# A change to a kernel

A Trainium2 kernel in Tile for eight cores. Each change is traced through the code before it is run; then its result is given, and at the end why.

## The inputs

From the reference program:

~~~python
kernel_name = 'mk_seq_preln_d1_jaxref_r8_93c2b7'
_drawn_inputs = setup_float32
def setup_float32(seed: int=0):
    np.random.seed(seed)
    _w = jnp.asarray
    def _L0_attn_setup():
        import jax, jax.numpy as jnp
        import numpy as np
        B, T, D = (2, 256, 128)
        H, DH = (16, 64)
        BASE = 10000.0
        def _rotate_half(u):
            u1, u2 = (u[..., :u.shape[-1] // 2], u[..., u.shape[-1] // 2:])
            return jnp.concatenate((-u2, u1), axis=-1)
        def _rope_cos_sin(seq_len, dim, dtype):
            inv_freq = 1.0 / BASE ** (jnp.arange(0, dim, 2, dtype=jnp.float32) / dim)
            t = jnp.arange(seq_len, dtype=jnp.float32)
            freqs = jnp.einsum('i,j->ij', t, inv_freq)
            emb = jnp.concatenate((freqs, freqs), axis=-1)
            return (emb.astype(dtype), jnp.cos(emb).astype(dtype), jnp.sin(emb).astype(dtype))
        key = jax.random.key(0)
        k1, k2, k3 = jax.random.split(key, 3)
        x = jax.random.normal(k1, (B, T, D), dtype=jnp.float32)
        qkv_w = jax.random.normal(k2, (3 * H * DH, D), dtype=jnp.float32) * np.sqrt(2.0 / (3 * H * DH))
        out_w = jax.random.normal(k3, (D, H * DH), dtype=jnp.float32) * np.sqrt(2.0 / D)
        return {'x': x, 'qkv_w': qkv_w, 'out_w': out_w}
    _L0_attn_in = _L0_attn_setup()
    def _L0_ffn_setup():
        import jax, jax.numpy as jnp
        import numpy as np
        CAPACITY_FACTOR = 1.25
        key = jax.random.key(0)
        ks = jax.random.split(key, 6)
        B, S, H, E = (4, 512, 128, 8)
        scale = 1.0 / np.sqrt(H)
        return {'tokens': jax.random.normal(ks[0], (B, S, H), dtype=jnp.float32), 'gate_w': jax.random.normal(ks[1], (E, H), dtype=jnp.float32) * scale, 'w1': jax.random.normal(ks[2], (E, H, H), dtype=jnp.float32) * scale, 'b1': jax.random.normal(ks[3], (E, H), dtype=jnp.float32) * 0.01, 'w2': jax.random.normal(ks[4], (E, H, H), dtype=jnp.float32) * scale, 'b2': jax.random.normal(ks[5], (E, H), dtype=jnp.float32) * 0.01}
    _L0_ffn_in = _L0_ffn_setup()
    _d = {'L0_attn_x': _L0_attn_in['x'], 'L0_attn_qkv_w': _L0_attn_in['qkv_w'], 'L0_attn_out_w': _L0_attn_in['out_w'], 'L0_ffn_gate_w': _L0_ffn_in['gate_w'], 'L0_ffn_w1': _L0_ffn_in['w1'], 'L0_ffn_b1': _L0_ffn_in['b1'], 'L0_ffn_w2': _L0_ffn_in['w2'], 'L0_ffn_b2': _L0_ffn_in['b2']}
    _x0 = _d['L0_attn_x']
    _d['L0_attn_x'] = jax.random.normal(jax.random.fold_in(jax.random.key(0), 1), (2, 1024, 128), dtype=_x0.dtype)
    del _x0
    return _d
def setup_float32(seed=0):
    import zlib
    import numpy as np
    out = dict(_drawn_inputs(seed))
    spreads = {}
    factors = {}
    for name, (base, spread) in spreads.items():
        noise = np.random.default_rng([zlib.crc32(name.encode()), seed]).standard_normal(out[name].shape)
        drawn = base * np.exp(spread * noise) if base else spread * noise
        out[name] = jnp.asarray(drawn.astype(out[name].dtype))
    for name, factor in factors.items():
        out[name] = (out[name] * factor).astype(out[name].dtype)
    return out
def setup_inputs():
    return {k: jnp.asarray(v).astype(jnp.bfloat16) for k, v in setup_float32(0).items()}
~~~

## The kernel

This version passes the check below. Lines that stand in the diff are not repeated here, as marked.

~~~python
import numpy as np
import ml_dtypes
import concourse.bass as bass
import concourse.tile as tile
from concourse import mybir
BF = mybir.dt.bfloat16
F32 = mybir.dt.float32
I32 = mybir.dt.int32
ALU = mybir.AluOpType
ACTF = mybir.ActivationFunctionType
AX = mybir.AxisListType
P = 128
T = 1024
CH = 512
NCH = 2
GROUPS = [list(range(8))]
LIM = 1.0e15
CAP = 320.0
CHUNKS = [(0, 512, 128), (512, 384, 96), (896, 128, 0)]
def input_shard_spec():
    return {
        "L0_attn_x": ("core_a", None, None),
        "L0_attn_out_w": (None, ("core_b", "hbm")),
    }
def _rope_tables():
    dh = 64
    inv = 1.0 / 10000.0 ** (np.arange(0, dh, 2, dtype=np.float32) / dh)
    f = np.outer(np.arange(T, dtype=np.float32), inv).astype(np.float32)
    e = np.concatenate([f, f], axis=1)
    cos, sin = np.cos(e).T, np.sin(e).T
    sin = np.concatenate([-sin[:32], sin[32:]], axis=0)
    cos = np.concatenate([cos, cos], axis=0)
    sin = np.concatenate([sin, sin], axis=0)
    out = np.zeros((NCH, P, 2, CH), np.float32)
    for c in range(NCH):
        out[c, :, 0] = cos[:, c * CH:(c + 1) * CH]
        out[c, :, 1] = sin[:, c * CH:(c + 1) * CH]
    return out.astype(ml_dtypes.bfloat16)
def kernel(tc, ins, outs):
    nc = tc.nc
    x_d = ins["L0_attn_x"]
    w_d = ins["L0_attn_qkv_w"]
    ow_d = ins["L0_attn_out_w"]
    gw_d = ins["L0_ffn_gate_w"]
    out = outs[0]
    cs_d = nc.inline_tensor(_rope_tables(), name="rope_cs")
    sel = np.zeros((8, P, 2), np.float32)
    for r in range(8):
        sel[r, :, r // 4] = 1.0
    sel_d = nc.inline_tensor(sel, name="bsel")
    with tc.sbuf_pool(name="const", bufs=1) as cp, tc.sbuf_pool(name="work", bufs=1) as wp, \
            tc.psum_pool(name="ps", bufs=1) as pp:
        def big(name, dt=F32):
            return pp.tile([P, 2, CH] if dt == F32 else [P, 2048], dt, name=name, tag="S", bufs=3)
        xr = cp.tile([P, 8, P], BF, name="xr")
        nc.sync.dma_start(out=xr[:, 0:4], in_=x_d[0, 0:512].rearrange("(t p) d -> p t d", p=P))
        hg_s = nc.scalar.snap(nc.scalar.partition_id() % 4)
        wt = cp.tile([P, 3, 256], BF, name="wt")
        nc.scalar.dma_start(out=wt[:], in_=w_d.rearrange("(s g p h) d -> g p s (h d)", s=3, g=4, p=P, h=2)[bass.ds(hg_s, 1)].rearrange("g p s e -> p (g s) e"))
        cs = cp.tile([P, NCH, 2, CH], BF, name="cs")
        nc.sync.dma_start(out=cs[:, 0], in_=cs_d[0])
        nc.sync.dma_start(out=xr[:, 4:8], in_=x_d[0, 512:1024].rearrange("(t p) d -> p t d", p=P))
        pid_y = nc.sync.partition_id()
        hg_y = nc.sync.snap(pid_y % 4)
        pid_y = nc.sync.snap(pid_y)
        ow = cp.tile([P, 256], BF, name="ow")
        nc.sync.dma_start(out=ow[:], in_=ow_d[:, :])
        nc.sync.dma_start(out=cs[:, 1], in_=cs_d[1])
        gw = cp.tile([8, P], BF, name="gw")
        nc.sync.dma_start(out=gw[:], in_=gw_d[:, :])
        bs = cp.tile([P, 2], F32, name="bs")
        nc.sync.dma_start(out=bs[:], in_=sel_d[bass.ds(pid_y, 1)].rearrange("o p t -> p (o t)"))
        xo = []
        for k, (q0, n, m) in enumerate(CHUNKS[:2]):
# ... lines 75 to 122 stand in the diff
            for i in range(4):
# ... lines 124 to 158 stand in the diff
            o, i = va[c][:, :, :, 0:64], ps[:].rearrange("p i (h d) -> p i h d", h=4)
            if c == 0:
# ... lines 161 to 233 stand in the diff
        xg = []
        def outproj(k):
            q0, n, m = CHUNKS[k]
            m_ = m or P
            ps = [pp.tile([P, 2, 136], F32, name=f"op{k}{b}", tag="S", bufs=3) for b in range(2 if m else 1)]
            for i in range(4 if m else 1):
                o = ps[i // 2][0:m_, i % 2]
                for p in range(2):
                    lt = OT[p][k][:, i * m_:(i + 1) * m_]
                    nc.tensor.matmul(o[:, :], lt, oT[:, p, 0:136], start=(p == 0), stop=False, skip_group_check=True)
                    nc.tensor.matmul(o[:, 128:136], lt, oT[:, p, 136:144], start=False, stop=(p == 1), skip_group_check=True)
            if m:
                for b, e in enumerate((nc.scalar.copy, nc.vector.tensor_copy)):
                    e(snd[k][:, 2 * b:2 * b + 2, 0:64].bitcast(BF), ps[b][0:m_, :, 0:128])
                    e(snd[k][:, 2 * b:2 * b + 2, 64:72], ps[b][0:m_, :, 128:136])
                nc.gpsimd.tensor_copy(snd[k][:, 4:8], snd[k][:, 0:4])
                pat = dict(rearrange="R P S F -> S P R F")
                src = snd[k][:]
# ... lines 252 to 259 stand in the diff
                inc = cc.remote_dma_broadcast_einops(rx[k][:], src, remote_sem=cc.sems[0], **pat)
                cc.wait_inc(cc.sems[0], inc, acquire=[rx[k][:]])
        x1 = [cp.tile([m, P], BF, name=f"x1{k}") for k, (q0, n, m) in enumerate(CHUNKS[:2])]
        allx = [cp.tile([m, 8, P], BF, name=f"allx{k}") for k, (q0, n, m) in enumerate(CHUNKS[:2])]
        oh = [cp.tile([m, 8], BF, name=f"oh{k}") for k, (q0, n, m) in enumerate(CHUNKS[:2])]
        hv = nc.vector.snap((nc.vector.partition_id() // 4) * 4)
        def top2(dst, lg, tg, m):
            m8 = wp.tile([m, 8], F32, name=f"m8{tg}")
            nc.vector.max(m8[:], lg)
            nc.vector.tensor_scalar(dst, lg, m8[:, 1:2], None, ALU.is_ge)
        def finish(k):
            q0, n, m = CHUNKS[k]
            xp = big(f"xp{k}")
            nc.tensor.matmul(xp[0:m, 0, 0:P], idb[0:m, 0:m], xo[k][:], start=True, stop=False)
            for r in range(8):
                nc.tensor.matmul(xp[0:m, 0, 0:P], idm[0:m, r // 4, 0:m], rx[k][:, r, 0:64].bitcast(BF), start=False, stop=(r == 7))
            nc.vector.tensor_copy(x1[k][:], xp[0:m, 0, 0:P])
            with tc.collective(replica_groups=GROUPS, shared_outs=[allx[k][:]], sems=1) as cc:
                inc = cc.remote_dma_broadcast_einops(allx[k][:], x1[k][:], remote_sem=cc.sems[0], repeat="R P F -> S P R F")
                cc.wait_inc(cc.sems[0], inc, acquire=[allx[k][:]])
            for b in range(2):
                nc.sync.dma_start(out=out[b, q0:q0 + n].rearrange("(g p) d -> p g d", p=m), in_=allx[k][:, 4 * b:4 * b + 4])
            lg = wp.tile([m, 8], F32, name=f"lg{k}")
# ... lines 283 to 328 stand in the diff
            xoT = wp.tile([P, P], BF, name=f"xoT{tg}")
            nc.vector.tensor_copy(xoT[:, 0:m], tp[:, 0:m])
            ps = big(f"xgp{tg}")
            for i in range(2):
                nc.tensor.matmul(ps[0:m, 0, 0:8], xoT[:, 0:m], gT[:, i], start=(i == 0), stop=(i == 1))
# ... lines 334 to 348 stand in the diff
            m = CHUNKS[k][2]
            nc.tensor.matmul(cps[0:1, 0, 0:8], ones[0:m, 0:1], oh[k][:], start=(k == 0), stop=(k == 1))
        cnt = cp.tile([1, 8], F32, name="cnt")
        nc.vector.tensor_copy(cnt[:], cps[0:1, 0, 0:8])
        cnta = cp.tile([1, 8, 8], F32, name="cnta")
# ... lines 354 to 361 stand in the diff
        xp = big("xpl")
        for b in range(2):
            nc.tensor.matmul(xp[:, 0, b * P:(b + 1) * P], idb[:], xlast[:, 4 * b], start=True, stop=False)
            for r in range(4):
                nc.tensor.matmul(xp[:, 0, b * P:(b + 1) * P], idb[:], rx[2][:, 4 * b + r, 0:64].bitcast(BF), start=False, stop=(r == 3))
        xl1 = cp.tile([P, 2, P], BF, name="xl1")
        nc.scalar.copy(xl1[:], xp[:, 0, 0:256].rearrange("p (b d) -> p b d", b=2))
# ... lines 369 to 386 stand in the diff
        nc.vector.tensor_scalar(redo[:], tmn[:], 0.0, None, ALU.is_lt)
~~~

## The check

Each version is built for the chip and then run in the instruction-level simulator with its race detector on. The run must end, and the outputs must be finite and agree with the reference within bounds. A version can fail by a data race, a semaphore race, a deadlock, NaN or inf, wrong values, a read of memory that it has not written, or a refusal by the build. The simulator fills memory that was never written with NaN and refuses most reads of bytes that still belong to an earlier tile. Tile gives a tile its slot at its first write; tiles of one tag take their slots in the order in which the code first writes them, while other ready work may be reordered; a deadlock over slots is found when the kernel is built. The race detector takes semaphore waits and drains, with what follows from them, as order. Queue order serves between TensorE's matmuls and transposes, except in the row-tile case below; on another engine it does not order a compute instruction's write after an earlier compute instruction's read, whatever the distance. It also counts as data races, when nothing orders them, two engines on one PSUM bank and 32-partition quadrant, reads included; two matmuls from different row tiles of one tiling mode into one bank and quadrant; and two Pool instructions in which different Q7 cores both read or both write the same 16 partitions, the cores being counted from each operand's start partition. A wait on an engine's compute instruction covers its earlier compute instructions. Most reads of SBUF or PSUM bytes last written under another tensor's name are refused, padding included.

## Change 1, to the kernel above

~~~diff
--- before.py
+++ after.py
@@ -75,48 +75,48 @@
             t = cp.tile([m, P], BF, name=f"xo{k}")
             nc.sync.dma_start(out=t[:], in_=x_d[0, q0:q0 + n].rearrange("(g p) d -> g p d", p=m)[bass.ds(hg_y, 1)].rearrange("g p d -> p (g d)"))
             xo.append(t)
+        nc.scalar.preload_act_table_set("natural_log_exp_and_others")
+        idb = cp.tile([P, P], BF, name="idb")
+        nc.gpsimd.memset(idb[:], 1.0)
+        nc.gpsimd.affine_select(out=idb[:], in_=idb[:], pattern=[[1, P]], compare_op=ALU.is_equal, fill=0.0, base=0, channel_multiplier=-1)
         wz = cp.tile([P, CH], BF, name="wz")
         nc.vector.memset(wz[:].bitcast(F32), 0.0)
         epst = cp.tile([P, 1], F32, name="epst")
         nc.vector.memset(epst[:], 1e-5)
-        lnd = cp.tile([P, 1], F32, name="lnd")
-        nc.scalar.activation(lnd[:], epst[:], ACTF.Ln)
-        idb = cp.tile([P, P], BF, name="idb")
-        nc.gpsimd.memset(idb[:], 1.0)
-        nc.gpsimd.affine_select(out=idb[:], in_=idb[:], pattern=[[1, P]], compare_op=ALU.is_equal, fill=0.0, base=0, channel_multiplier=-1)
+        idr = cp.tile([P, P], BF, name="idr")
+        iv, rv_ = idb[:].rearrange("p (g u c) -> p g u c", u=2, c=16), idr[:].rearrange("p (g u c) -> p g u c", u=2, c=16)
+        nc.vector.tensor_copy(rv_[:, :, 0], iv[:, :, 1])
+        nc.vector.tensor_copy(rv_[:, :, 1], iv[:, :, 0])
         wrm = big("wrm")
         for i in range(6):
             nc.tensor.matmul(wrm[:, 0], wz[:, 0:P], wz[:], start=True, stop=True)
-        qz = [[cp.tile([P, 2, CH], BF, name=f"qz{p}{c}") for c in range(NCH)] for p in range(2)]
+        qm = [[cp.tile([P, 2, CH], BF, name=f"qm{p}{c}") for c in range(NCH)] for p in range(2)]
         kt = [[cp.tile([P, CH], BF, name=f"kt{p}{c}") for c in range(NCH)] for p in range(2)]
         va = [cp.tile([P, 4, 4, 65], BF, name=f"va{c}") for c in range(NCH)]
-        for c in range(NCH):
-            for p in range(2):
-                e = nc.vector if c == 0 else nc.gpsimd
-                e.memset(qz[p][c][64:128, 0, :].bitcast(F32), 0.0)
-                e.memset(qz[p][c][0:64, 1, :].bitcast(F32), 0.0)
-        for c in range(NCH):
-            nc.gpsimd.memset(va[c][:, :, :, 64:65], 1.0)
         ones = cp.tile([P, 2], BF, name="ones")
-        nc.gpsimd.memset(ones[:, 0:1], 1.0)
-        nc.gpsimd.memset(ones[:, 1:2], -1.0)
         idm = cp.tile([P, 2, P], BF, name="idm")
-        wps = big("wps", BF)
-        for i in range(6):
-            nc.tensor.transpose(wps[:, i * P:(i + 1) * P], wt[:, i // 2, (i % 2) * P:(i % 2 + 1) * P], idb[:])
+        rcs = cp.tile([P, 3, 16], F32, name="rcs")
+        nc.gpsimd.memset(rcs[:], 1.0)
         wT = cp.tile([P, 3, 256], BF, name="wT")
-        nc.scalar.copy(wT[:, 0:2].rearrange("d s (p h) -> d s h p", h=2), wps[:, 0:512].rearrange("d (s h p) -> d s h p", s=2, h=2))
-        nc.scalar.copy(wT[:, 2:3].rearrange("d s (p h) -> d s h p", h=2), wps[:, 512:768].rearrange("d (s h p) -> d s h p", s=1, h=2))
         wR = cp.tile([P, 2, 256], BF, name="wR")
-        src = wT[:, 0:2, :].rearrange("d s (h u c) -> d (s h) u c", u=2, c=32)
-        dst = wR[:].rearrange("d s (h u c) -> d (s h) u c", u=2, c=32)
-        nc.gpsimd.tensor_copy(dst[:, :, 0, :], src[:, :, 1, :])
-        nc.gpsimd.tensor_copy(dst[:, :, 1, :], src[:, :, 0, :])
+        def weights():
+            wps = big("wps", BF)
+            wrp = big("wrp")
+            for i in range(4):
+                nc.tensor.transpose(wps[:, i * P:(i + 1) * P], wt[:, i // 2, (i % 2) * P:(i % 2 + 1) * P], idb[:])
+            for i in range(4):
+                nc.tensor.matmul(wrp[:, 0, i * P:(i + 1) * P], wt[:, i // 2, (i % 2) * P:(i % 2 + 1) * P], idr[:], start=True, stop=True)
+            for i in range(4, 6):
+                nc.tensor.transpose(wps[:, 1024 + (i - 4) * P:1024 + (i - 3) * P], wt[:, i // 2, (i % 2) * P:(i % 2 + 1) * P], idb[:])
+            nc.scalar.copy(wT[:, 0:2].rearrange("d s (p h) -> d s h p", h=2), wps[:, 0:512].rearrange("d (s h p) -> d s h p", s=2, h=2))
+            nc.vector.tensor_copy(wR[:].rearrange("d s (p h) -> d s h p", h=2), wrp[:, 0].rearrange("d (s h p) -> d s h p", s=2, h=2))
+            nc.scalar.copy(wT[:, 2:3].rearrange("d s (p h) -> d s h p", h=2), wps[:, 1024:1280].rearrange("d (s h p) -> d s h p", s=1, h=2))
         xT = [cp.tile([P, CH], BF, name=f"xT{c}") for c in range(NCH)]
         def norm(c):
             st = wp.tile([P, 4, 6], F32, name=f"st{c}")
             mv = wp.tile([P, 4, 2], F32, name=f"mv{c}")
             rs = wp.tile([P, 4], F32, name=f"rs{c}")
+            nm = wp.tile([P, 4], F32, name=f"nm{c}")
             xl = wp.tile([P, 4, P], BF, name=f"xl{c}")
             for i in range(4):
                 nc.vector.bn_stats(st[:, i], xr[:, 4 * c + i])
@@ -124,35 +124,31 @@
                 nc.vector.bn_aggr(mv[:, i], st[:, i])
             nc.scalar.activation(rs[:], mv[:, :, 1], ACTF.Ln, bias=epst[:])
             nc.scalar.activation(rs[:], rs[:], ACTF.Exp, scale=-0.5)
+            if c == 0:
+                nc.vector.scalar_tensor_tensor(nm[:], mv[:, :, 0], -1.0, rs[:], ALU.mult, ALU.mult)
             tp = big(f"tp{c}", BF)
-            for i in range(4):
-                e = nc.vector if (i % 2 == 0 and c == 0) else nc.gpsimd
-                e.tensor_scalar(xl[:, i], xr[:, 4 * c + i], mv[:, i, 0:1], rs[:, i:i + 1], ALU.subtract, ALU.mult)
+            for i in (0, 2, 1, 3):
+                if c == 0 and i >= 2:
+                    nc.scalar.activation(xl[:, i], xr[:, 4 * c + i], ACTF.Identity, bias=nm[:, i:i + 1], scale=rs[:, i:i + 1])
+                else:
+                    e = nc.vector if c == 0 else nc.gpsimd
+                    e.tensor_scalar(xl[:, i], xr[:, 4 * c + i], mv[:, i, 0:1], rs[:, i:i + 1], ALU.subtract, ALU.mult)
                 nc.tensor.transpose(tp[:, i * P:(i + 1) * P], xl[:, i], idb[:])
-            if c == 0:
-                nc.scalar.copy(xT[c][:], tp[:, 0:CH])
-            else:
-                nc.vector.tensor_copy(xT[c][:], tp[:, 0:CH])
-        def qk(c, p):
-            for s in (1, 0):
-                ps = big(f"pj{c}{p}{s}")
-                nc.tensor.matmul(ps[:, 0], wT[:, s, p * P:(p + 1) * P], xT[c][:], start=True, stop=True)
-                nc.tensor.matmul(ps[:, 1], wR[:, s, p * P:(p + 1) * P], xT[c][:], start=True, stop=True)
-                m = wp.tile([P, 2, CH], BF, name=f"m{c}{p}{s}", tag="m", bufs=4)
-                if c == 0 and p == 0 and s == 1:
-                    r = wp.tile([P, 2, CH], BF, name="rawk")
-                    nc.scalar.copy(r[:], ps[:])
-                    nc.gpsimd.tensor_tensor(m[:, 0], r[:, 0], cs[:, c, 0], ALU.mult)
-                    nc.vector.tensor_tensor(m[:, 1], r[:, 1], cs[:, c, 1], ALU.mult)
-                else:
-                    nc.vector.tensor_tensor(m[:], ps[:], cs[:, c], ALU.mult)
-                e = nc.vector if c == 0 and p == 0 else nc.gpsimd
-                if s == 0:
-                    e.tensor_tensor(qz[p][c][0:64, 0], m[0:64, 0], m[0:64, 1], ALU.add)
-                    e.tensor_tensor(qz[p][c][64:128, 1], m[64:128, 0], m[64:128, 1], ALU.add)
-                else:
-                    e.tensor_tensor(kt[p][c][:], m[:, 0], m[:, 1], ALU.add)
+            nc.vector.tensor_copy(xT[c][:], tp[:, 0:CH])
+        def proj(c, p, s):
+            ps = big(f"pj{c}{p}{s}")
+            nc.tensor.matmul(ps[:, 0], wT[:, s, p * P:(p + 1) * P], xT[c][:], start=True, stop=True)
+            nc.tensor.matmul(ps[:, 1], wR[:, s, p * P:(p + 1) * P], xT[c][:], start=True, stop=True)
+            m = qm[p][c] if s == 0 else wp.tile([P, 2, CH], BF, name=f"m{c}{p}", tag="m", bufs=2)
+            src = ps
+            if c == 0 and s == 0:
+                src = wp.tile([P, 2, CH], BF, name=f"raw{c}{p}", tag="raw", bufs=2)
+                nc.scalar.copy(src[:], ps[:])
+            nc.vector.tensor_tensor(m[:], src[:], cs[:, c], ALU.mult)
+            if s == 1:
+                nc.vector.tensor_tensor(kt[p][c][:], m[:, 0], m[:, 1], ALU.add)
         def vproj(c):
+            nc.gpsimd.memset(va[c][:, :, :, 64:65], 1.0)
             ps = pp.tile([P, 4, 256], F32, name=f"pv{c}", tag="S", bufs=3)
             for i in range(4):
                 nc.tensor.matmul(ps[:, i], xT[c][:, i * P:(i + 1) * P], wT[:, 2], start=True, stop=True)
@@ -161,73 +157,82 @@
                 nc.scalar.copy(o, i)
             else:
                 nc.vector.tensor_copy(o, i)
-        dmx = cp.tile([P, 3, 2, 16], F32, name="dmx")
-        nc.gpsimd.memset(dmx[:], 1.0)
         OT = [[cp.tile([P, n], BF, name=f"OT{p}{k}") for k, (q0, n, m) in enumerate(CHUNKS)] for p in range(2)]
-        def attend(k, heads):
-            q0, n, _ = CHUNKS[k]
-            nt = n // P
-            t0 = q0 // P
-            c, off = q0 // CH, q0 % CH
-            nh = len(heads)
-            tg = f"{k}{heads[0]}"
-            per = 1 if nh * nt * 65 <= 512 else nh
-            accs = [pp.tile([P, nh // per, nt, 65], F32, name=f"acc{tg}{b}", tag="acc", bufs=2) for b in range(per)]
-            hb = nh // per
-            nk = t0 + nt
-            jj = 2 if nh * n * 2 <= 1024 else 1
-            for j0 in range(0, nk, jj):
-                i0 = max(0, j0 - t0) if jj == 1 else 0
+        class Attend:
+            def __init__(self, k, heads):
+                self.k, self.heads = k, heads
+                q0, n, _ = CHUNKS[k]
+                self.n, self.nt, self.t0 = n, n // P, q0 // P
+                self.c, self.off = q0 // CH, q0 % CH
+                nh = self.nh = len(heads)
+                self.tg = f"{k}{heads[0]}"
+                self.per = 1 if nh * self.nt * 65 <= 512 else nh
+                self.hb = nh // self.per
+                self.accs = None
+                self.nk = self.t0 + self.nt
+                self.jj = 2 if k == 2 else 1
+            def step(self, j0):
+                n, nt, t0, c, off, nh, heads, hb, tg = self.n, self.nt, self.t0, self.c, self.off, self.nh, self.heads, self.hb, self.tg
+                if self.accs is None:
+                    self.accs = [pp.tile([P, hb, nt, 65], F32, name=f"acc{tg}{b}", tag="acc", bufs=2) for b in range(self.per)]
                 ps = big(f"s{tg}{j0}")
-                pt = wp.tile([P, 2, CH], BF, name=f"p{tg}{j0}", tag="pt", bufs=4)
-                if jj == 1:
-                    psv, ptv = ps[:].unsqueeze(1), pt[:].unsqueeze(1)
-                    psv = [ps[:, h, 0:n] for h in range(nh)]
-                    ptv = [pt[:, h, 0:n] for h in range(nh)]
-                    for a, h in enumerate(heads):
-                        nc.tensor.matmul(ps[:, a, i0 * P:n], kt[h // 2][j0 // 4][:, (j0 % 4) * P:(j0 % 4 + 1) * P],
-                                         qz[h // 2][c][:, h % 2, off + i0 * P:off + n], start=True, stop=True)
-                    nc.scalar.activation(pt[:, 0:nh, i0 * P:n], ps[:, 0:nh, i0 * P:n], ACTF.Exp, scale=0.125)
+                pt = wp.tile([P, 2, CH], BF, name=f"p{tg}{j0}", tag="pt", bufs=6)
+                i0 = max(0, j0 - t0) if self.jj == 1 else 0
+                blk = {}
+                for jx in range(self.jj):
+                    j = j0 + jx
+                    for pr in range(nh // 2):
+                        w0 = (jx * 2 + pr) * P if self.jj == 2 else i0 * P
+                        w1 = w0 + P if self.jj == 2 else n
+                        for u in range(2):
+                            for a in range(2):
+                                h = heads[2 * pr + a]
+                                r0 = 64 * a
+                                nc.tensor.matmul(ps[:, a, w0:w1], kt[h // 2][j // 4][r0:r0 + 64, (j % 4) * P:(j % 4 + 1) * P],
+                                                 qm[h // 2][c][r0:r0 + 64, u, off + i0 * P:off + n], start=(u == 0), stop=(u == 1))
+                        for a in range(2):
+                            for i in range(i0, nt):
+                                b0 = w0 + (i - i0) * P
+                                blk[jx, 2 * pr + a, i] = pt[:, a, b0:b0 + P]
+                if self.jj == 2:
+                    nc.scalar.activation(pt[:], ps[:], ACTF.Exp, scale=0.125)
                 else:
-                    assert n == P
-                    for jx in range(2):
-                        j = j0 + jx
-                        for a, h in enumerate(heads):
-                            nc.tensor.matmul(ps[:, jx, a * P:(a + 1) * P], kt[h // 2][j // 4][:, (j % 4) * P:(j % 4 + 1) * P],
-                                             qz[h // 2][c][:, h % 2, off:off + n], start=True, stop=True)
-                    nc.scalar.activation(pt[:, :, 0:nh * P], ps[:, :, 0:nh * P], ACTF.Exp, scale=0.125)
-                for jx in range(jj):
+                    nc.scalar.activation(pt[:, :, i0 * P:n], ps[:, :, i0 * P:n], ACTF.Exp, scale=0.125)
+                for jx in range(self.jj):
                     j = j0 + jx
                     if j >= t0:
-                        if jj == 1:
-                            dg = pt[:, 0:nh, i0 * P:(i0 + 1) * P]
+                        if self.jj == 1:
+                            dg, pat = pt[:, :, i0 * P:(i0 + 1) * P], [[0, 2], [1, P]]
                         else:
-                            dg = pt[:, jx, 0:nh * P].rearrange("p (h q) -> p h q", q=P)
-                        nc.gpsimd.affine_select(out=dg, in_=dg, pattern=[[0, nh], [1, P]], compare_op=ALU.is_ge,
+                            dg, pat = pt[:, :, jx * 256:jx * 256 + 256].rearrange("p a (b q) -> p a b q", q=P), [[0, 2], [0, 2], [1, P]]
+                        nc.gpsimd.affine_select(out=dg, in_=dg, pattern=pat, compare_op=ALU.is_ge,
                                                 fill=0.0, base=0, channel_multiplier=-1)
-                    for a, h in enumerate(heads):
-                        for i in range(max(0, j - t0), nt):
-                            lt = pt[:, a, i * P:(i + 1) * P] if jj == 1 else pt[:, jx, a * P:(a + 1) * P]
-                            nc.tensor.matmul(accs[a // hb][:, a % hb, i, :], lt, va[j // 4][:, j % 4, h, :],
+                    for i in range(max(0, j - t0), nt):
+                        for a, h in enumerate(heads):
+                            nc.tensor.matmul(self.accs[a // hb][:, a % hb, i, :], blk[jx, a, i], va[j // 4][:, j % 4, h, :],
                                              start=(j == 0 and i == 0 and a % hb == 0), stop=(j == t0 + i), skip_group_check=True)
-            rc = wp.tile([P, nh, nt], F32, name=f"rc{tg}")
-            o = wp.tile([P, nt, nh, 64], BF, name=f"o{tg}")
-            for b in range(per):
-                nc.vector.reciprocal(rc[:, b * hb:(b + 1) * hb].unsqueeze(3), accs[b][:, :, :, 64:65])
-                nc.vector.tensor_tensor(o[:, :, b * hb:(b + 1) * hb, :].rearrange("p i h d -> p h i d"), accs[b][:, :, :, 0:64],
-                                        rc[:, b * hb:(b + 1) * hb].unsqueeze(3).to_broadcast([P, hb, nt, 64]), ALU.mult)
-                fl = dmx[:, k, :, (heads[0] + b * hb) * nt:(heads[0] + (b + 1) * hb) * nt].rearrange("p t (h i) -> p t h i", i=nt)
-                nc.vector.tensor_copy(fl[:, 0].unsqueeze(3), accs[b][:, :, :, 64:65])
-                nc.gpsimd.tensor_copy(fl[:, 1], rc[:, b * hb:(b + 1) * hb])
-            for pr in range(nh // 2):
-                p = heads[2 * pr] // 2
-                tp = big(f"ot{tg}{pr}", BF)
-                for i in range(nt):
-                    nc.tensor.transpose(tp[:, i * P:(i + 1) * P], o[:, i, 2 * pr:2 * pr + 2].rearrange("p h d -> p (h d)"), idb[:])
-                if k == 2 and pr == 1:
-                    nc.scalar.copy(OT[p][k][:], tp[:, 0:n])
-                else:
-                    nc.vector.tensor_copy(OT[p][k][:], tp[:, 0:n])
+            def steps(self):
+                return [lambda j=j: self.step(j) for j in range(0, self.nk, self.jj)]
+            def fin(self):
+                k, n, nt, nh, heads, hb, tg = self.k, self.n, self.nt, self.nh, self.heads, self.hb, self.tg
+                o = wp.tile([P, nt, nh, 64], BF, name=f"o{tg}")
+                for b, acc in enumerate(self.accs):
+                    rc = rcs[:, k, (heads[0] + b * hb) * nt:(heads[0] + (b + 1) * hb) * nt].rearrange("p (h i) -> p h i", i=nt).unsqueeze(3)
+                    nc.vector.reciprocal(rc, acc[:, :, :, 64:65])
+                    nc.vector.tensor_tensor(o[:, :, b * hb:(b + 1) * hb, :].rearrange("p i h d -> p h i d"), acc[:, :, :, 0:64],
+                                            rc.to_broadcast([P, hb, nt, 64]), ALU.mult)
+                for pr in range(nh // 2):
+                    p = heads[2 * pr] // 2
+                    tp = big(f"ot{tg}{pr}", BF)
+                    for i in range(nt):
+                        nc.tensor.transpose(tp[:, i * P:(i + 1) * P], o[:, i, 2 * pr:2 * pr + 2].rearrange("p h d -> p (h d)"), idb[:])
+                    if k == 2 and pr == 1:
+                        nc.scalar.copy(OT[p][k][:], tp[:, 0:n])
+                    else:
+                        nc.vector.tensor_copy(OT[p][k][:], tp[:, 0:n])
+        def run(*lists):
+            for f in [f for l in lists for f in l]:
+                f()
         SW = [72, 72, 80]
         snd = [cp.tile([m or P, 8 if m else 1, w], F32, name=f"snd{k}") for k, ((q0, n, m), w) in enumerate(zip(CHUNKS, SW))]
         rx = [cp.tile([m or P, 8, w], F32, name=f"rx{k}") for k, ((q0, n, m), w) in enumerate(zip(CHUNKS, SW))]
@@ -252,8 +257,13 @@
             else:
                 nc.scalar.copy(snd[k][:, 0, 0:64].bitcast(BF), ps[0][:, 0, 0:128])
                 nc.scalar.copy(snd[k][:, 0, 64:72], ps[0][:, 0, 128:136])
-                nc.gpsimd.memset(snd[k][:, 0, 73:80], 0.0)
-                nc.vector.reduce_max(snd[k][:, 0, 72:73], dmx[:].rearrange("p a b c -> p (a b c)"), axis=AX.X)
+                nc.gpsimd.memset(snd[k][:, 0, 74:80], 0.0)
+                rf = rcs[:].rearrange("p a b -> p (a b)")
+                mm = wp.tile([P, 2], F32, name="mm")
+                nc.vector.tensor_reduce(mm[:, 0:1], rf, axis=AX.X, op=ALU.max)
+                nc.vector.tensor_reduce(mm[:, 1:2], rf, axis=AX.X, op=ALU.min)
+                nc.vector.tensor_scalar(snd[k][:, 0, 72:73], mm[:, 0:1], LIM, None, ALU.is_gt)
+                nc.vector.tensor_scalar(snd[k][:, 0, 73:74], mm[:, 1:2], 1.0 / LIM, None, ALU.is_lt)
                 pat = dict(repeat="R P F -> S P R F")
                 src = snd[k][:, 0]
             with tc.collective(replica_groups=GROUPS, shared_outs=[rx[k][:]], sems=1) as cc:
@@ -283,46 +293,38 @@
             nc.vector.tensor_reduce(lg[:], rx[k][:, bass.ds(hv, 4), 64:72].rearrange("p r e -> p e r"), axis=AX.X, op=ALU.add)
             nc.vector.tensor_tensor(lg[:], lg[:], xg[k][:], ALU.add)
             top2(oh[k][:], lg[:], k, m)
-        norm(0)
-        qk(0, 0)
-        vproj(0)
-        qk(0, 1)
-        attend(0, [0, 1])
-        norm(1)
-        gsum = wp.tile([8, 1], F32, name="gsum")
-        gwf = wp.tile([8, P], F32, name="gwf")
-        nc.gpsimd.tensor_scalar(gwf[:], gw[:], 1.0 / P, None, ALU.mult)
-        nc.vector.reduce_sum(gsum[:], gwf[:], axis=AX.X)
-        nc.gpsimd.tensor_scalar(gwf[:], gw[:], gsum[:], None, ALU.subtract)
-        g2 = wp.tile([8, 2, P], BF, name="g2")
-        nc.gpsimd.tensor_copy(g2[:, 0], gwf[:])
-        nc.gpsimd.tensor_tensor(g2[:, 1], gwf[:], g2[:, 0], ALU.subtract)
-        wps2 = big("wps2", BF)
-        for i in range(2):
-            nc.tensor.transpose(wps2[:, i * P:(i + 1) * P], ow[:, i * P:(i + 1) * P], idb[:])
-            nc.tensor.transpose(wps2[:, 256 + i * 8:264 + i * 8], g2[:, i], idb[0:8, 0:8])
+        gT = cp.tile([P, 2, 8], BF, name="gT")
         oT = cp.tile([P, 2, 144], BF, name="oT")
-        gT = cp.tile([P, 2, 8], BF, name="gT")
-        nc.vector.tensor_copy(oT[:, :, 0:128], wps2[:, 0:256].rearrange("p (a b) -> p a b", b=P))
-        nc.vector.tensor_copy(gT[:], wps2[:, 256:272].rearrange("p (a b) -> p a b", b=8))
-        gps = big("gps")
-        for p in range(2):
+        xlast = cp.tile([P, 8, P], BF, name="xlast")
+        def gate_rows():
+            gsum = wp.tile([8, 1], F32, name="gsum")
+            gwf = wp.tile([8, P], F32, name="gwf")
+            g2 = wp.tile([8, 2, P], BF, name="g2")
+            nc.vector.reduce_sum(gsum[:], gw[:], axis=AX.X)
+            nc.vector.tensor_scalar(gsum[:], gsum[:], 1.0 / P, None, ALU.mult)
+            nc.vector.tensor_scalar(gwf[:], gw[:], gsum[:], None, ALU.subtract)
+            nc.vector.tensor_copy(g2[:, 0], gwf[:])
+            nc.vector.tensor_tensor(g2[:, 1], gwf[:], g2[:, 0], ALU.subtract)
+            nc.gpsimd.memset(ones[:, 0:1], 1.0)
+            nc.gpsimd.memset(ones[:, 1:2], -1.0)
+            for b in range(2):
+                nc.gpsimd.tensor_scalar(idm[:, b], idb[:], bs[:, b:b + 1], None, ALU.mult)
+            return g2
+        def out_weights(g2):
+            wps2 = big("wps2", BF)
             for i in range(2):
-                nc.tensor.matmul(gps[:, 0, p * 8:p * 8 + 8], ow[:, p * P:(p + 1) * P], gT[:, i], start=(i == 0), stop=(i == 1))
-        gwo = wp.tile([P, 2, 8], F32, name="gwo")
-        nc.vector.tensor_copy(gwo[:], gps[:, 0, 0:16].rearrange("p (a b) -> p a b", b=8))
-        nc.gpsimd.tensor_copy(oT[:, :, 128:136], gwo[:])
-        nc.gpsimd.tensor_tensor(oT[:, :, 136:144], gwo[:], oT[:, :, 128:136], ALU.subtract)
-        for b in range(2):
-            nc.gpsimd.tensor_scalar(idm[:, b], idb[:], bs[:, b:b + 1], None, ALU.mult)
-        qk(1, 0)
-        attend(0, [2, 3])
-        vproj(1)
-        qk(1, 1)
-        xlast = cp.tile([P, 8, P], BF, name="xlast")
-        with tc.collective(replica_groups=GROUPS, shared_outs=[xlast[:]], sems=1) as cc:
-            inc = cc.remote_dma_broadcast_einops(xlast[:], xr[:, 7], remote_sem=cc.sems[0], repeat="R P F -> S P R F")
-            cc.wait_inc(cc.sems[0], inc, acquire=[xlast[:]])
+                nc.tensor.transpose(wps2[:, i * P:(i + 1) * P], ow[:, i * P:(i + 1) * P], idb[:])
+                nc.tensor.transpose(wps2[:, 256 + i * 8:264 + i * 8], g2[:, i], idb[0:8, 0:8])
+            nc.vector.tensor_copy(gT[:], wps2[:, 256:272].rearrange("p (a b) -> p a b", b=8))
+            nc.vector.tensor_copy(oT[:, :, 0:128], wps2[:, 0:256].rearrange("p (a b) -> p a b", b=P))
+            gps = big("gps")
+            for p in range(2):
+                for i in range(2):
+                    nc.tensor.matmul(gps[:, 0, p * 8:p * 8 + 8], ow[:, p * P:(p + 1) * P], gT[:, i], start=(i == 0), stop=(i == 1))
+            gwo = wp.tile([P, 2, 8], F32, name="gwo")
+            nc.vector.tensor_copy(gwo[:], gps[:, 0, 0:16].rearrange("p (a b) -> p a b", b=8))
+            nc.vector.tensor_copy(oT[:, :, 128:136], gwo[:])
+            nc.vector.tensor_tensor(oT[:, :, 136:144], gwo[:], oT[:, :, 128:136], ALU.subtract)
         def xgate(tg, rows, m):
             tp = big(f"xgt{tg}", BF)
             nc.tensor.transpose(tp[:, 0:m], rows, idb[0:m, 0:m])
@@ -334,15 +336,61 @@
             t = cp.tile([m, 8], F32, name=f"xg{tg}")
             nc.vector.tensor_copy(t[:], ps[0:m, 0, 0:8])
             return t
+        A = {(k, h): Attend(k, [h, h + 1]) for k in (0, 1) for h in (0, 2)}
+        A[2] = Attend(2, [0, 1, 2, 3])
+        weights()
+        norm(0)
+        proj(0, 0, 1)
+        proj(0, 0, 0)
+        vproj(0)
+        proj(0, 1, 0)
+        a = A[0, 0].steps()
+        run(a[0:1])
+        proj(0, 1, 1)
+        run(a[1:4])
+        norm(1)
+        A[0, 0].fin()
+        a = A[0, 2].steps()
+        run(a[0:1])
+        proj(1, 0, 0)
+        run(a[1:3])
+        proj(1, 0, 1)
+        run(a[3:4])
+        a = A[1, 0].steps()
+        run(a[0:1])
+        A[0, 2].fin()
+        run(a[1:2])
+        vproj(1)
+        g2 = gate_rows()
+        run(a[2:3])
+        out_weights(g2)
+        run(a[3:4])
         outproj(0)
-        attend(1, [0, 1])
-        for k in range(2):
-            xg.append(xgate(k, xo[k][:], CHUNKS[k][2]))
+        run(a[4:5])
+        proj(1, 1, 0)
+        run(a[5:7])
+        proj(1, 1, 1)
+        A[1, 0].fin()
+        with tc.collective(replica_groups=GROUPS, shared_outs=[xlast[:]], sems=1) as cc:
+            inc = cc.remote_dma_broadcast_einops(xlast[:], xr[:, 7], remote_sem=cc.sems[0], repeat="R P F -> S P R F")
+            cc.wait_inc(cc.sems[0], inc, acquire=[xlast[:]])
+        a = A[1, 2].steps()
+        run(a[0:1])
+        xg.append(xgate(0, xo[0][:], CHUNKS[0][2]))
+        run(a[1:2])
+        xg.append(xgate(1, xo[1][:], CHUNKS[1][2]))
+        run(a[2:4])
+        finish(0)
+        run(a[4:7])
+        A[1, 2].fin()
+        a = A[2].steps()
+        run(a[0:1])
+        outproj(1)
+        run(a[1:2])
         xgl = [xgate(f"l{b}", xlast[:, 4 * b], P) for b in range(2)]
-        finish(0)
-        attend(1, [2, 3])
-        outproj(1)
-        attend(2, [0, 1, 2, 3])
+        run(a[2:4])
+        A[2].fin()
+        outproj(2)
         finish(1)
         cps = big("cps")
         for k in range(2):
@@ -354,8 +402,7 @@
         with tc.collective(replica_groups=GROUPS, shared_outs=[cnta[:]], sems=1) as cc:
             inc = cc.remote_dma_broadcast_einops(cnta[:], cnt[:], remote_sem=cc.sems[0], repeat="R P F -> S P R F")
             cc.wait_inc(cc.sems[0], inc, acquire=[cnta[:]])
-        outproj(2)
-        prev = cp.tile([1, 16], F32, name="prev")
+        prev = cp.tile([1, 40], F32, name="prev")
         nc.vector.memset(prev[:], 0.5)
         nc.vector.tensor_reduce(prev[:, 0:8], cnta[:].rearrange("p r e -> p e r"), axis=AX.X, op=ALU.add)
         nc.vector.tensor_scalar(prev[:, 0:8], prev[:, 0:8], CAP + 0.5, None, ALU.subtract)
@@ -369,18 +416,16 @@
         nc.sync.dma_start(out=out[:, 896:1024].rearrange("b p d -> p b d"), in_=xl1[:])
         ohl = cp.tile([P, 2, 8], BF, name="ohl")
         lgl = wp.tile([P, 2, 8], F32, name="lgl")
-        flg = cp.tile([P, 8], BF, name="flg")
         for b in range(2):
             nc.vector.tensor_reduce(lgl[:, b], rx[2][:, 4 * b:4 * b + 4, 64:72].rearrange("p r e -> p e r"), axis=AX.X, op=ALU.add)
             nc.vector.tensor_tensor(lgl[:, b], lgl[:, b], xgl[b][:], ALU.add)
             top2(ohl[:, b], lgl[:, b], f"l{b}", P)
-        nc.vector.tensor_scalar(flg[:].unsqueeze(2), rx[2][:, :, 72:73], LIM, None, ALU.is_gt)
         cpl = big("cpl")
-        nc.tensor.matmul(cpl[0:1, 0, 8:16], ones[:, 1:2], flg[:], start=True, stop=True)
+        nc.tensor.matmul(cpl[0:1, 0, 8:40], ones[:, 1:2], rx[2][:, :, 72:74].bitcast(BF), start=True, stop=True)
         for b in range(2):
             nc.tensor.matmul(cpl[0:1, 0, 0:8], ones[:, 0:1], ohl[:, b], start=(b == 0), stop=(b == 1))
-        tot = wp.tile([1, 16], F32, name="tot")
-        nc.vector.tensor_tensor(tot[:], cpl[0:1, 0, 0:16], prev[:], ALU.add)
+        tot = wp.tile([1, 40], F32, name="tot")
+        nc.vector.tensor_tensor(tot[:], cpl[0:1, 0, 0:40], prev[:], ALU.add)
         tmn = wp.tile([1, 1], F32, name="tmn")
         nc.vector.tensor_reduce(tmn[:], tot[:], axis=AX.X, op=ALU.min)
         redo = cp.tile([1, 1], I32, name="redo")
~~~

### Trace

1. Hunks in order.
- Constants: table preload, `idb` moved earlier, new `idr`, `qz` becomes `qm` with its zeroing removed, `dmx` becomes `rcs`, and `weights()` uses two S tiles (`wps`, `wrp`).
- `norm`: new `nm`, and for c=0 two row blocks go through a ScalarE Identity.
- `qk` becomes `proj`; tag "m" drops to 2 bufs and a "raw" tag of 2 appears. `vproj` takes over the ones column of `va`.
- `attend` becomes class `Attend`: 64-row score matmuls, "pt" with 6 bufs, "acc" still 2.
- `outproj(2)`: two flags in columns 72 and 73. Gate work moves into functions.
- The main order is interleaved. `prev` and `tot` grow to 40 columns, and `flg` is replaced by a bitcast matmul.

2. Is the permuted weight the same as the removed `wR`? The old code swapped 32-wide blocks of e = 2p+h, which are 16-wide blocks of p. `rv_[:, :, 0]` takes `iv[:, :, 1]`, so `idr[p, c]` is 1 at p = c+16. `wrp` therefore holds w at the swapped p, and `wR[:].rearrange("d s (p h) -> d s h p", h=2)` restores e. Each product selects one bf16 value, so it is exact. The four matmuls into `wrp[:, 0]` each start and finish alone, so one clearing another's bits costs nothing. `wps` columns 1024 to 1279 begin at byte 2048, the tile's second bank. Columns 768 to 1023 stay unwritten and unread. This agrees.

3. `norm(0)`: `nm` = mean·(-1)·rs, then Identity(rs·x + nm) equals (x-mean)·rs. Blocks 0 and 1 go to VectorE, 2 and 3 to ScalarE. The Trainium skill's ScalarE page allows [P,1] scale and bias operands and says cheap functions fill every set. For c=1, `nm` is neither written nor read. The builder's body of `preload_act_table_set` is not printed.

4. `proj`: `qm[:,0]` = q·cos and `qm[:,1]` = rot(q)·sin; `kt` is the sum. The score is kt·qm0 + kt·qm1, with start at u=0 and stop at u=1. At most one input is PSUM (`ps`), the other being `cs` in SBUF. Are the removed zeros needed? Operands are now `[r0:r0 + 64]` of both `kt` and `qm`, so the other head's rows never enter.

5. Do the row tiles meet in one bank? Rows 0 to 63 (a=0) write `ps[:, 0, ...]`; rows 64 to 127 (a=1) write `ps[:, 1, ...]`. Each half is 512 fp32, one 2 KiB bank. The order is u0a0, u0a1, u1a0, u1a1: two groups are open, but in different banks. For k=2, regions (jx·2+pr)·128 in bank a run to completion before the next start there. A later tile in the slot follows the Exp read, and its release orders PE behind that. This closes on the PSUM bank × quadrant rule.

6. `step` by hand. k=0, j0=0: i0=0, columns 0:512. j0=1: columns 128:512, `qm` 128:512, with block i at 128+(i-1)·128 = 128i. j0=3: columns 384:512. k=1: n=384, off=0, t0=4, j0=6 gives i0=2, columns 256:384. k=2: off=384, steps 0, 2, 4, 6; j=6 is unmasked and j=7 masks columns 256:512 of both halves, exactly pr 0 and 1 of jx=1. Each Exp range equals the matmul range, so no unwritten score is read.

7. Accumulators. k=0: 2·4·65=520 gives per=2, hb=1; k=1: 390 gives per=1, hb=2; k=2: 260 gives hb=4. The loop is now i outer, a inner. The start falls on j=0, i=0, a%hb=0, which is still the first matmul into each bank. Later columns find clear bits and overwrite. The sum stays right.

8. Can the "acc" slots lock? `A[1,0]` step 0 comes before `A[0,2].fin()`, while both slots belong to `A[0,2]`. Its first PV matmul must wait. The release needs `reciprocal` and `tensor_tensor` on VectorE, which read `acc` and write `rcs` and `o`; neither needs `A[1,0]`. The fin transposes come later on PE and are not accessors of acc. The score tile before them is freed by Exp, which needs only a "pt" slot, and of six at most a few are held. There is no cycle.

9. Other tags. S: three slots, taken by wrm, wps, wrp, tp0 in turn; wrm needs no reader. `xp0` waits on peers' `rx[0]`, sent in `outproj(0)` before any core reaches `finish(0)`. The "m" tag: slot of m00 is rewritten by m10 on VectorE after the `kt` add read it. PE scores waited on that add, and the m10 product waits on a later PE projection, so a wait chain orders them. "raw" has two uses for two slots.

10. Producer order. `A[1,0]` step 4 needs `kt[0][1]` and `va[1]`: `proj(1, 0, 1)` and `vproj(1)` come earlier. `A[1,2]` needs `proj(1,1,0)` and `proj(1,1,1)`, both earlier. `outproj(0)` follows `A[0, 2].fin()` and `out_weights(g2)`. `idm` and `ones` come from `gate_rows()` before `finish(0)`; `xg[0]` comes before it too. `outproj(2)` follows `A[2].fin()`. `xlast` is received before the `xgl` reads. The Pool work added all starts at partition 0, so cores keep their own partitions.

11. `rcs`: all 48 columns are set to 1.0, then 16, 12 and 4 are overwritten. For finite ordinary denominators neither flag fires. `snd[2]` is written at 0:64, 64:72, 72, 73 and 74:80, so all 80 columns are defined before the broadcast.

12. Flag matmul: `rx[2][:, :, 72:74].bitcast(BF)` is 8×4 = 32 columns, into `cpl[0:1, 0, 8:40]`, also 32. fp32 1.0 is 0x3F800000, whose halves are bf16 0 and 1.0, so no NaN can arise. The later start on columns 0:8 clears bits only after the flag group has ended. Is a [P,8,4] moving operand against a [1,32] output accepted? Element counts agree and the partition is dim 0. The Trainium skill does not say how the builder compares shapes; this stays a small risk. `tot` and `prev` are both 40 wide, with 0.5 in the flag columns.

13. Space: raw replaces rawk (+2048), m loses 4096, pt gains 4096, idr adds 256; `qm` equals `qz`. Growth is small. Precision: the q half is rounded before its rotation for c=0, and the two terms are added in fp32 afterwards, a bf16-scale change.

14. Weighing: no fault is established. The riskiest new accesses are the two row tiles, closed by `ps[:, a, w0:w1]` putting each in its own bank, and the early `acc` tile, closed by `fin` needing nothing from it. What remains is builder acceptance of the bitcast operand and the preload call. The forecast is a pass.

Verdict before the run: it passes the check (chance of passing: 80 in 100).

### Result

The version passed the check.

## Why change 1 passed

A near version read memory that it had not written, or went out of bounds:

~~~text
concourse.bass_interp.WorkerFailure: Worker process crashed during simulation: 2 (exit code 1), 3 (exit code 1), 4 (exit code 1), 5 (exit code 1), 7 (exit code 1), 8 (exit code 1)
Worker 2 raised RuntimeError: Attempt to read data for sbuf tensor rcs_155 (id: 30) accessed memory that's partially uninitialized
(The other workers' errors are in this exception's `raised`, and on stderr.)
~~~

From that version to this one:

~~~diff
--- before.py
+++ after.py
@@ -97,4 +97,5 @@
         idm = cp.tile([P, 2, P], BF, name="idm")
         rcs = cp.tile([P, 3, 16], F32, name="rcs")
+        nc.gpsimd.memset(rcs[:], 1.0)
         wT = cp.tile([P, 3, 256], BF, name="wT")
         wR = cp.tile([P, 2, 256], BF, name="wR")
@@ -258,5 +259,5 @@
                 nc.scalar.copy(snd[k][:, 0, 64:72], ps[0][:, 0, 128:136])
                 nc.gpsimd.memset(snd[k][:, 0, 74:80], 0.0)
-                rf = rcs[:].rearrange("p a b -> p (a b)")[:, 0:36]
+                rf = rcs[:].rearrange("p a b -> p (a b)")
                 mm = wp.tile([P, 2], F32, name="mm")
                 nc.vector.tensor_reduce(mm[:, 0:1], rf, axis=AX.X, op=ALU.max)
~~~

The easiest place to break is the flag reduction in `outproj(2)`. `rcs` is `[P, 3, 16]`, and `fin` fills row k from `heads[0] * nt` on with one reciprocal per head and q tile: 4·4 = 16 columns for k=0, 4·3 = 12 for k=1 and 4·1 = 4 for k=2. In the flattened view the written columns are 0:16, 16:28 and 32:36. Columns 28:32 and 36:48 are never written by `fin`.

The near version had no memset and reduced `[:, 0:36]`. That range stops before the tail but still spans the four-column hole 28:32. Its message names `rcs_155` and says "partially uninitialized", which fits; it does not print the columns, so the hole is a count from the code. The refusal is the check's rule on reading unwritten memory.

Here `nc.gpsimd.memset(rcs[:], 1.0)` defines all 48 columns under the same tensor's name, so the full reductions are legal. The fill is also neutral: 1.0 is neither above `LIM` nor below `1.0 / LIM`, so the 16 padding columns cannot raise a flag. Tile orders the reciprocals after the memset, because both write `rcs`.

The row-tiled scores also hold: `ps[:, a, w0:w1]` gives each row tile its own bank.

On a chip. No chip run of this version is shown, and a pass in the simulator leaves that open.

The trace in hindsight. Step 11 decided it: `rcs` is set to 1.0 over 48 columns before 16 + 12 + 4 = 32 are overwritten, leaving 16 as fill. It did not place the gap at 28:32, which is what the near version read, and step 14 ranked other accesses as riskier.

Step 2's "`idr[p, c]` is 1 at p = c+16" is false for half the columns: it holds for u=0, while `rv_[:, :, 1]` takes `iv[:, :, 0]`, giving p = c-16 for u=1. The swap still agrees with the old one. The same step's "Columns 768 to 1023 stay unwritten" names only part of the gap: `weights()` writes columns 0:512 and 1024:1280 of `wps`, so 512:1024 and 1280:2048 stay unwritten, and none of them is read.

Step 9's "before any core reaches `finish(0)`" is too strong. The code orders the two on each core alone, so a fast core may reach `finish(0)` before a slow one has sent. No cycle follows, because `outproj(0)` needs nothing from any core's `finish(0)`.

Two doubts were left to the builder: the bitcast `[P, 8, 4]` operand against 32 output columns in step 12, and the preload call in step 3. The pass shows that the build accepts both.

To carry over. When a padded table with rows of different fill is reduced as one flat range, list the written columns row by row and look for holes inside the range as well as past its end. Any fill must be written before the reduction, a fill of the whole tile before the real values too, and be neutral to each threshold on the reduced value.
